# Attention block: mask placement in the row-max pass, timing of the PV matmuls, pass scheduling and tidying of semaphore names

A Trainium2 kernel in raw Bass, reviewed for correctness before it was run.

## The reference

~~~python
import numpy as np
import jax
import jax.numpy as jnp
def _softmax(x, axis=-1):
    return jax.nn.softmax(x, axis=axis)
def _gelu(x):
    return jax.nn.gelu(x, approximate=True)
def _silu(x):
    return jax.nn.silu(x)
def _sigmoid(x):
    return jax.nn.sigmoid(x)
def _layernorm(x, axis=-1, eps=1e-05):
    m = jnp.mean(x, axis=axis, keepdims=True)
    v = jnp.var(x, axis=axis, keepdims=True)
    return (x - m) / jnp.sqrt(v + eps)
def _scatter_add(tgt, idx, src, axis=0):
    return tgt.at[idx].add(src)
def _segment_sum(src, seg, n):
    return jax.ops.segment_sum(src, seg, n)
kernel_name = 'mk_prb_d1_jaxref_r4_c800f6'
def setup_inputs(seed: int=0):
    np.random.seed(seed)
    _w = jnp.asarray
    def _L0_attn_setup():
        import jax, jax.numpy as jnp
        import numpy as np
        B, S, D = (2, 512, 256)
        N_HEADS, N_KV_HEADS = (16, 4)
        HEAD_DIM = D // N_HEADS
        KV_GROUPS = N_HEADS // N_KV_HEADS
        ROPE_BASE = 10000.0
        def _apply_rope(t, cos, sin):
            t1, t2 = jnp.split(t, 2, axis=-1)
            return jnp.concatenate([t1 * cos - t2 * sin, t1 * sin + t2 * cos], axis=-1)
        key = jax.random.key(seed)
        ks = jax.random.split(key, 5)
        s = 0.02
        return {'x': jax.random.normal(ks[0], (B, S, D), dtype=jnp.float32), 'wq': jax.random.normal(ks[1], (D, D), dtype=jnp.float32) * s, 'wk': jax.random.normal(ks[2], (D, N_KV_HEADS * HEAD_DIM), dtype=jnp.float32) * s, 'wv': jax.random.normal(ks[3], (D, N_KV_HEADS * HEAD_DIM), dtype=jnp.float32) * s, 'wo': jax.random.normal(ks[4], (D, D), dtype=jnp.float32) * s}
    _L0_attn_in = _L0_attn_setup()
    def _L0_ffn_setup():
        import jax, jax.numpy as jnp
        import numpy as np
        B, N, D = (4, 512, 256)
        SPARSITY = 0.01
        key = jax.random.key(seed)
        k1, k2, k3 = jax.random.split(key, 3)
        x = jax.random.normal(k1, (B, N, D), dtype=jnp.float32)
        spatial = jax.random.normal(k2, (D, D), dtype=jnp.float32) * 0.02
        freq = jnp.fft.fft(spatial, axis=-1)
        k = int(D * SPARSITY)
        mag = jnp.abs(freq)
        kth = jax.lax.top_k(mag, k)[0][:, -1:]
        w_sparse = jnp.where(mag >= kth, freq, 0.0 + 0j)
        bias = jax.random.normal(k3, (D,), dtype=jnp.float32) * 0.01
        return {'x': x, 'w_freq_real': jnp.real(w_sparse).astype(jnp.float32), 'w_freq_imag': jnp.imag(w_sparse).astype(jnp.float32), 'bias': bias}
    _L0_ffn_in = _L0_ffn_setup()
    _d = {'L0_attn_x': _L0_attn_in['x'], 'L0_attn_wq': _L0_attn_in['wq'], 'L0_attn_wk': _L0_attn_in['wk'], 'L0_attn_wv': _L0_attn_in['wv'], 'L0_attn_wo': _L0_attn_in['wo'], 'L0_ffn_w_freq_real': _L0_ffn_in['w_freq_real'], 'L0_ffn_w_freq_imag': _L0_ffn_in['w_freq_imag'], 'L0_ffn_bias': _L0_ffn_in['bias']}
    _x0 = _d['L0_attn_x']
    _d['L0_attn_x'] = jax.random.normal(jax.random.fold_in(jax.random.key(seed), 1), (2, 2048, 256), dtype=_x0.dtype)
    del _x0
    return _d
def reference(L0_attn_x, L0_attn_wq, L0_attn_wk, L0_attn_wv, L0_attn_wo, L0_ffn_w_freq_real, L0_ffn_w_freq_imag, L0_ffn_bias):
    def _L0_attn_ref(x, wq, wk, wv, wo):
        import jax, jax.numpy as jnp
        import numpy as np
        B, S, D = (2, 512, 256)
        N_HEADS, N_KV_HEADS = (16, 4)
        HEAD_DIM = D // N_HEADS
        KV_GROUPS = N_HEADS // N_KV_HEADS
        ROPE_BASE = 10000.0
        def _apply_rope(t, cos, sin):
            t1, t2 = jnp.split(t, 2, axis=-1)
            return jnp.concatenate([t1 * cos - t2 * sin, t1 * sin + t2 * cos], axis=-1)
        Bx, Sx, Dx = x.shape
        q = (x @ wq).reshape(Bx, Sx, N_HEADS, HEAD_DIM)
        k = (x @ wk).reshape(Bx, Sx, N_KV_HEADS, HEAD_DIM)
        v = (x @ wv).reshape(Bx, Sx, N_KV_HEADS, HEAD_DIM)
        half = HEAD_DIM // 2
        inv_freq = 1.0 / ROPE_BASE ** (jnp.arange(0, half, dtype=jnp.float32) / half)
        pos = jnp.arange(Sx, dtype=jnp.float32)
        ang = pos[:, None] * inv_freq[None, :]
        cos = jnp.cos(ang)[:, None, :]
        sin = jnp.sin(ang)[:, None, :]
        q = _apply_rope(q, cos, sin)
        k = _apply_rope(k, cos, sin)
        k = jnp.broadcast_to(k[:, :, None, :, :], (Bx, Sx, KV_GROUPS, N_KV_HEADS, HEAD_DIM)).reshape(Bx, Sx, N_HEADS, HEAD_DIM)
        v = jnp.broadcast_to(v[:, :, None, :, :], (Bx, Sx, KV_GROUPS, N_KV_HEADS, HEAD_DIM)).reshape(Bx, Sx, N_HEADS, HEAD_DIM)
        scale = 1.0 / jnp.sqrt(jnp.float32(HEAD_DIM))
        scores = jnp.einsum('bshd,bthd->bhst', q, k) * scale
        causal = jnp.tril(jnp.ones((Sx, Sx), dtype=bool))
        scores = jnp.where(causal[None, None, :, :], scores, jnp.float32(-jnp.inf))
        attn = jax.nn.softmax(scores, axis=-1)
        out = jnp.einsum('bhst,bthd->bshd', attn, v).reshape(Bx, Sx, Dx)
        return out @ wo
    def _L0_ffn_ref(x, w_freq_real, w_freq_imag, bias):
        import jax, jax.numpy as jnp
        import numpy as np
        B, N, D = (4, 512, 256)
        SPARSITY = 0.01
        w = jax.lax.complex(w_freq_real, w_freq_imag)
        x_freq = jnp.fft.fft(x, axis=-1)
        y_freq = jnp.einsum('bnd,do->bno', x_freq, w)
        y = jnp.real(jnp.fft.ifft(y_freq, axis=-1))
        return y + bias
    x = L0_attn_x
    xn = _layernorm(x, axis=-1)
    x = x + _L0_attn_ref(xn, L0_attn_wq, L0_attn_wk, L0_attn_wv, L0_attn_wo) + _L0_ffn_ref(xn, L0_ffn_w_freq_real, L0_ffn_w_freq_imag, L0_ffn_bias)
    return x
_drawn_inputs = setup_inputs
def setup_inputs(seed=0):
    import zlib
    import numpy as np
    out = dict(_drawn_inputs(seed))
    spreads = {}
    factors = {'L0_attn_wq': 8.0,
     'L0_attn_wk': 8.0,
     'L0_attn_wv': 8.0,
     'L0_attn_wo': 8.0,
     'L0_ffn_bias': 27.383}
    for name, (base, spread) in spreads.items():
        noise = np.random.default_rng([zlib.crc32(name.encode()), seed]).standard_normal(out[name].shape)
        drawn = base * np.exp(spread * noise) if base else spread * noise
        out[name] = jnp.asarray(drawn.astype(out[name].dtype))
    for name, factor in factors.items():
        out[name] = (out[name] * factor).astype(out[name].dtype)
    return out
~~~

## The kernel before

This version passed the check below.

Parts that the change does not touch are left out, as marked.

~~~python
import concourse.bass as bass
from concourse import mybir
from contextlib import ExitStack
def attention_fourier_block(nc, x, wq, wk, wv, wo, w_re, w_im, bias, dft, rope, out):
    fp32 = mybir.dt.float32
    bf16 = mybir.dt.bfloat16
    ALU = mybir.AluOpType
    ACT = mybir.ActivationFunctionType
    AX = mybir.AxisListType
    P = 128
    NB, SEQ, D = x.shape
    KV = 4
    HD = wk.shape[1] // KV
    NH = D // HD
    R = NH // KV
    HALF = HD // 2
    TILES = SEQ // P
    CH = 512
    CT = CH // P
    NJ = SEQ // CH
    STEPS = NJ * KV
    QK = D + KV * HD
    QKV = QK + KV * HD
    KC = D // P
    PAIRS = TILES // 2
    ROWS = 3 * 2 * HD
    SHIFT = 2
    PARTS = 1024
    BLK = PARTS // P
    VW = 32
    LOADS = 12
    NEG = -1.0e30
    EPS = 1e-5
    CREDIT = 2
    PAIRED = 4
    FIRST = 1
    LOADED = 16
    QUADS = KV * NJ * (NJ + 1) // 2
    RING = 3
    USES = ((4, 4, 2, 2), (4, 4, 2, 1), (4, 4, 4, 1), (4, 4, 2, 2))
    BANKS = [16 * j + sum(USES[j]) for j in range(NJ)]
    x_v = x.rearrange("b (t p) d -> p (b t) d", p=P)
    out_v = out.rearrange("b (t p) d -> p (b t) d", p=P)
    scratch = nc.dram_tensor("parts_scratch", [NB * NJ, PARTS, CH], bf16, kind="Internal").ap()
    ctx = ExitStack()
    with ctx:
        def sb(name, shape, dt):
            return ctx.enter_context(nc.sbuf_tensor(name, shape, dt))
        def pb(name, shape, dt):
            return ctx.enter_context(nc.psum_tensor(name, shape, dt))
        def sem(name):
            return ctx.enter_context(nc.semaphore(name))
# ... lines 53 to 57 left out
        prob = share[:, 0:4096].rearrange("p (u r s) -> p u r s", u=2, r=R)
        oraw = share[:, 4096:12288].rearrange("p (n s) -> p n s", n=STEPS)
        pT = share[:, 0:4096].bitcast(bf16).rearrange("p (c k s) -> p c k s", c=2, k=BLK)
        W2 = 2 * QK
# ... lines 62 to 67 left out
        NT = 2
# ... lines 69 to 84 left out
        identb = sb("identb", [P, P], bf16)
        mask = sb("mask", [P, CH], fp32)
        maskb = sb("maskb", [P, P], bf16)
        o_n = sb("o_n", [P, 2, D], fp32)
# ... lines 89 to 92 left out
        std = sb("std", [P, NB * TILES], fp32)
        rstd = sb("rstd", [P, NB * TILES], fp32)
        tmp = sb("tmp", [P, NB * TILES], fp32)
        tmp2 = sb("tmp2", [P, NB * TILES], fp32)
        pmax = sb("pmax", [P, R, CT, NJ], fp32)
        smax = sb("smax", [P, R * CT], fp32)
        spart = sb("spart", [P, SHIFT, R * CT], bf16)
        spartT = sb("spartT", [P, SHIFT * R * CT], bf16)
        rl = sb("rl", [P, NH], fp32)
        psA = pb("psA", [P, 4, 512], fp32)
        psS = pb("psS", [P, RING, 512], fp32)
        psO = pb("psO", [P, 512], fp32)
        ps_parts = [psO[:, :].bitcast(bf16), psS[:, 2, :].bitcast(bf16)]
        S = {n: sem(n) for n in (
            "w_in", "bias_in", "table_in", "const_ready", "ones_ready", "negated", "wq_scaled", "t_acc", "t_copied", "m_acc", "m_copied",
            "bn_ready", "stat_ready", "var_ready", "std_ready", "newton", "rstd_ready",
            "xn_ready", "xn_transposed", "xnT_ready", "qkv_ready", "ffn_ready", "qk_ready", "v_ready",
            "ffn_copied", "base_ready", "bias_step", "bias_ready", "cos_ready", "sin_ready", "rot_ready", "part1_ready", "rest_ready",
            "part2_ready", "rot_half", "parts_ready", "parts_transposed", "partsT_ready", "parts_stored", "stacks_in",
            "a_scores", "a_reduced", "smax_ready", "spart1_ready", "spart2_ready", "spartT_ready", "shift_in",
            "scores_ready", "probs_ready", "diag_masked", "pv_done", "o_copied",
            "o_transposed", "rl_ready", "o_normed", "on_transposed", "onT_ready", "wo_done", "out_ready", "out_stored", "unit_seen", "stats_seen", "scores_seen", "batch_seen", "sp_seen")}
        x_in = [sem(f"x_in{c}") for c in range(NJ)]
        def quads_before(b, j, g):
            return b * QUADS + 2 * j * (j + 1) + g * (j + 1)
        def step_of(b, j, g):
            return b * STEPS + 4 * j + g
        def n_in_batch(j, g):
            return 4 * j + g
        def banks_before(b, j, g):
            return b * KV * sum(BANKS) + KV * sum(BANKS[:j]) + g * BANKS[j]
        def slots(engine, b, one):
            for j in range(NJ):
                low = 1 if j == 0 else 0
                high = KV - 1 if j == NJ - 1 else KV
                if low:
                    one(j, 0)
                with engine.Fori(low, high) as g:
                    one(j, g)
                if high < KV:
                    one(j, KV - 1)
        def on_pe(n):
            return n < 2 * KV
        def units(j):
            found, banks = [], 0
            for i in range(CT):
                part = [j * i + f for f in range(j)]
                part.insert(j // 2, TILES + i)
                for u in part:
                    diag = u - TILES if u >= TILES else None
                    count = R if diag is None else USES[j][diag]
                    banks += count
                    found.append((u if diag is None else CT * j + diag, 0 if diag is None else diag * P, count, banks, diag))
            return found
        def a_uses(j):
            full = [((2 * h, 2 * h + 1), i, q) for q in range(j) for i in range(CT) for h in range(2)]
            diag = [(range(R), 0, j), (range(R), 1, j)] + [((2 * h, 2 * h + 1), i, j) for i in (2, 3) for h in range(2)]
            order, taken = [], 0
            for k, use in enumerate(diag):
                upto = (k + 1) * len(full) // len(diag)
                order += full[taken:upto] + [use]
                taken = upto
            return order
        A_USES = [(n, m, len(a_uses(n // KV)), use) for n in range(STEPS) for m, use in enumerate(a_uses(n // KV))]
        ALL = len(A_USES)
        PRE = 2 * len(a_uses(0))
        SLACK = 3.0
        DIAG_A, DIAG_B = 0.1, 0.1
        def a_weight(v):
            heads, i, q = A_USES[v][3]
            return 1.0 if q < A_USES[v][0] // KV else len(heads) * (DIAG_A + (i + 1) / CT) / 2
        def b_weight(n, u):
            return DIAG_B + (1 - DIAG_B) * (1 - units(n // KV)[u][1] / CH)
        dates = []
        begins, total = 0.0, 0.0
        for n in range(STEPS):
            nq = n // KV + 1
            total += sum(a_weight(v) for v in range(ALL) if A_USES[v][0] == n)
            if n > 1:
                dates.append((begins - SLACK, total))
            begins += sum(b_weight(n, u) for u in range(4 * nq))
        plan = []
        at, done, spent = PRE, sum(a_weight(v) for v in range(PRE)), 0.0
        aim = done
        for n in range(STEPS):
            plan.append([])
            for u in range(4 * (n // KV + 1)):
                w = b_weight(n, u)
                rate = max([(need - aim) / max(date - spent, w) for date, need in dates if need > aim + 1e-9], default=0.0)
                aim += rate * w
                spent += w
                while at < ALL and done + a_weight(at) <= aim + 0.01:
                    done += a_weight(at)
                    at += 1
                plan[-1].append(at)
        assert at == ALL
        for n in range(1, STEPS):
            assert plan[n - 1][-1] > max(v for v in range(ALL) if A_USES[v][0] == n)
        def score_bank(tail, k):
            if tail:
                return psA[:, k % 5 - RING, :] if k % 5 >= RING else psS[:, k % 5, :]
            return psS[:, k % RING, :]
        EARLY = {2: (1,), 3: (1, 2)}
        def early(uses, k):
            return EARLY[min(uses, 3)].count(k) if uses >= 2 else 0
        PV_AT, PV_AT_TAIL = 2, 3
        block = ctx.enter_context(nc.Block())
        @block.sync
        def _(sp):
            def load_x(b):
                for c in range(NJ):
                    t0 = b * TILES + c * CT
                    sp.dma_start(x_sb[:, t0:t0 + CT, :], x_v[:, t0:t0 + CT, :]).then_inc(x_in[c], 16)
            def load_shift(b, n):
                sp.wait_ge(S["spartT_ready"], b * STEPS + n + 1 + FIRST)
                rows = q_st[ROWS:ROWS + SHIFT, n, :, :].rearrange("o r (i k s) -> o (r i) k s", i=CT, k=CT)
                for k in range(CT):
                    sp.dma_start(rows[:, :, k, :], spartT[32 * k:32 * (k + 1), :]).then_inc(S["shift_in"], 16)
            sp.dma_start(dft_sb, dft.rearrange("m (c p) n -> p m c n", p=P)).then_inc(S["table_in"], 16)
            sp.dma_start(wf[:, 0], w_re.rearrange("(c p) n -> p c n", p=P)).then_inc(S["table_in"], 16)
            sp.dma_start(wf[:, 1], w_im.rearrange("(c p) n -> p c n", p=P)).then_inc(S["table_in"], 16)
# ... lines 214 to 226 left out
            with sp.Fori(0, NB) as b:
                for c in range(NJ):
                    cc = b * NJ + c
                    sp.wait_ge(S["partsT_ready"], (cc + 1) * CT + CREDIT)
                    sp.dma_start(scratch[cc].rearrange("(k p) s -> p k s", p=P), pT[:, c % 2]).then_inc(S["parts_stored"], 16)
                    if c == NJ - 1:
# ... lines 233 to 239 left out
                    for row, part in enumerate((0, 1, 0, 1, 2, 0)):
                        sp.dma_start(k_st[row * HD:(row + 1) * HD, :, c * CH:(c + 1) * CH],
                                     scratch[cc, part * QK + D:(part + 1) * QK, :].rearrange("(g d) s -> d g s", g=KV)).then_inc(S["stacks_in"], 16)
                with sp.Fori(1, STEPS) as n:
                    load_shift(b, n)
                with sp.Fori(0, NJ) as j:
                    sp.wait_ge(S["out_ready"], b * TILES + j * CT + CT + CREDIT)
                    sp.dma_start(out_v[:, bass.ds(b * TILES + j * CT, CT), :], x_sb[:, bass.ds(b * TILES + j * CT, CT), :]).then_inc(S["out_stored"], 16)
            sp.wait_ge(S["out_stored"], NB * NJ * 16)
        @block.gpsimd
        def _(pool):
# ... lines 251 to 261 left out
            nc.gpsimd.affine_select(out=mask[:, :], in_=mask[:, :], compare_op=ALU.is_ge, fill=NEG, base=CH - P,
                                    pattern=[[-1, CH]], channel_multiplier=1).then_inc(S["const_ready"], 1)
            nc.gpsimd.affine_select(out=maskb[:, :], in_=maskb[:, :], compare_op=ALU.is_ge, fill=NEG, base=0,
                                    pattern=[[-1, P]], channel_multiplier=1).then_inc(S["const_ready"], 1)
            nc.gpsimd.memset(v_sb[:, :, :, HD:HD + 1], 1.0).then_inc(S["const_ready"], 1)
            pool.wait_ge(S["const_ready"], 12)
            nc.gpsimd.memset(k_st[ROWS:ROWS + SHIFT, :, :], -1.0).then_inc(S["ones_ready"], 1)
            pool.wait_ge(S["ones_ready"], 1)
            pool.sem_inc(S["base_ready"], PAIRED)
# ... lines 271 to 300 left out
        def _(act):
# ... lines 302 to 309 left out
            for m in range(2):
                for c in range(KC):
                    act.wait_ge(S["t_acc"], 2 * m + c + 1)
                    nc.scalar.activation(tT[:, m, c, :], psA[:, 2 * m + c, 0:D], ACT.Copy,
                                         scale=(1.0 if m == 0 else -1.0) / D).then_inc(S["t_copied"], 1)
            act.wait_ge(S["var_ready"], 1)
            nc.scalar.activation(std[:, 0:TILES], var[:, 0:TILES], ACT.Sqrt).then_inc(S["std_ready"], 1)
            act.wait_ge(S["w_in"], 80)
            for c in range(KC):
                act.wait_ge(S["m_acc"], c + 1)
                nc.scalar.activation(w_sb[:, c, QKV:QKV + D], psS[:, c, 0:D], ACT.Copy).then_inc(S["m_copied"], 1)
            with act.Fori(0, NB) as b:
                def body(kb, u, do_x, do_qk, do_t):
# ... lines 323 to 327 left out
                    if do_qk:
# ... lines 329 to 332 left out
                        for e in range(2):
                            act.wait_ge(S["qkv_ready"], 2 * p + e + 1)
                            nc.scalar.activation(v_sb[:, t + e:t + e + 1, :, 0:HD].rearrange("p o g d -> p (o g) d"),
                                                 psA[:, 2 * e, QK:QKV].rearrange("p (g d) -> p g d", g=KV), ACT.Copy).then_inc(S["v_ready"], 1)
                            nc.scalar.activation(qk_sb[:, par, e, :], psA[:, 2 * e, 0:QK], ACT.Copy).then_inc(S["qk_ready"], 1)
                            act.wait_ge(S["base_ready"], 2 * p - 2 + PAIRED)
                            act.wait_ge(S["ffn_ready"], 2 * p + e + 1 + PAIRED)
                            nc.scalar.activation(ffn_sb[:, par, e, :], psA[:, 2 * e + 1, 0:D], ACT.Copy).then_inc(S["ffn_copied"], 1)
                    if do_t:
                        p = b * PAIRS + kb + u - 3
# ... lines 343 to 355 left out
                def one(j, g):
                    tail = isinstance(g, int) and 4 * j + g == STEPS - 1
                    first = 4 * quads_before(b, j, g)
                    for u, (_, s0, count, banks, _) in enumerate(units(j)):
                        hp = R // count
                        w = CH - s0
                        act.wait_ge(S["pv_done"], first + u + 1)
                        for k in range(count):
                            bank = banks - count + k
# ... lines 365 to 372 left out
                copy_sums(STEPS - 1, (b + 1) * 4 * QUADS)
                act.wait_ge(S["var_ready"], b + 2)
                nc.scalar.activation(std[:, TILES:2 * TILES], var[:, TILES:2 * TILES], ACT.Sqrt).then_inc(S["std_ready"], 1)
                def onT(j, i):
                    t = b * TILES + 4 * j + i
                    act.wait_ge(S["on_transposed"], t + 1 + CREDIT)
                    act.wait_ge(S["wo_done"], t + 1)
                    nc.scalar.activation(o_nT[:, i % 2, :], psS[:, i % 2, 0:D], ACT.Copy).then_inc(S["onT_ready"], 1)
                with act.Fori(0, NJ) as j:
                    for i in range(CT):
                        onT(j, i)
        @block.vector
        def _(dve):
# ... lines 386 to 391 left out
            dve.wait_ge(S["table_in"], 48)
            nc.vector.tensor_scalar(wf[:, 2], wf[:, 0], -1.0, None, ALU.mult).then_inc(S["negated"], 1)
            def moments(batch, done):
                bt = slice(batch * TILES, (batch + 1) * TILES)
                for t in range(batch * TILES, (batch + 1) * TILES):
                    if t % CT == 0:
                        dve.wait_ge(x_in[t // CT % NJ], (batch + 1) * 16)
                    nc.vector.bn_stats(bn[:, t, :], x_sb[:, t, :]).then_inc(S["bn_ready"], 1)
                dve.wait_ge(S["bn_ready"], (done + 1) * TILES)
                dve.sem_inc(S["stats_seen"], 1)
                for t in range(batch * TILES, (batch + 1) * TILES):
                    nc.vector.bn_aggr(stat[:, t, :], bn[:, t, :]).then_inc(S["stat_ready"], 1)
                dve.wait_ge(S["stat_ready"], (done + 1) * TILES)
                dve.sem_inc(S["stats_seen"], 1)
                nc.vector.tensor_scalar(var[:, bt], stat[:, bt, 1], EPS, None, ALU.add).then_inc(S["var_ready"], 1)
            def newton(batch, done):
                bt = slice(batch * TILES, (batch + 1) * TILES)
                dve.wait_ge(S["std_ready"], done + 1)
                dve.sem_inc(S["stats_seen"], 1)
                nc.vector.reciprocal(tmp[:, bt], std[:, bt]).then_inc(S["newton"], 1)
                dve.wait_ge(S["newton"], 5 * done + 1)
                nc.vector.tensor_tensor(tmp2[:, bt], tmp[:, bt], tmp[:, bt], ALU.mult).then_inc(S["newton"], 1)
                dve.wait_ge(S["newton"], 5 * done + 2)
                nc.vector.tensor_tensor(std[:, bt], tmp2[:, bt], var[:, bt], ALU.mult).then_inc(S["newton"], 1)
                dve.wait_ge(S["newton"], 5 * done + 3)
                dve.sem_inc(S["stats_seen"], 1)
                nc.vector.tensor_scalar(tmp2[:, bt], std[:, bt], -0.5, 1.5, ALU.mult, ALU.add).then_inc(S["newton"], 1)
                dve.wait_ge(S["newton"], 5 * done + 4)
                nc.vector.tensor_tensor(rstd[:, bt], tmp[:, bt], tmp2[:, bt], ALU.mult).then_inc(S["newton"], 1)
            dve.wait_ge(S["bias_in"], 16)
            nc.vector.memset(bias_p[:, :], 0.0).then_inc(S["bias_step"], 1)
# ... lines 423 to 432 left out
            for c in range(KC):
                nc.vector.tensor_scalar(w_sb[:, c, 0:D].rearrange("p (g r d) -> p g r d", g=KV, r=R),
                                        wq_raw[:, c, :].rearrange("p (r g d) -> p g r d", g=KV, r=R),
                                        float(HD) ** -0.5, None, ALU.mult).then_inc(S["wq_scaled"], 1)
            newton(0, 0)
            with dve.Fori(0, NB) as b:
                dve.wait_ge(S["newton"], 5 * (b + 1))
                dve.sem_inc(S["stats_seen"], 1)
                def body(kb, u, do_n, do_r):
                    p = b * PAIRS + kb + u
                    def normalise(e):
# ... lines 444 to 446 left out
                        nc.vector.tensor_scalar(xn[:, u % 2, e, :], x_sb[:, bass.ds(t, 1), :].rearrange("p o n -> p (o n)"),
                                                stat[:, bass.ds(t, 1), 0:1].rearrange("p o n -> p (o n)"), rstd[:, bass.ds(t, 1)],
                                                ALU.subtract, ALU.mult).then_inc(S["xn_ready"], 1)
                    if not do_r:
                        if do_n:
                            normalise(0)
                            normalise(1)
                        return
                    q = p - 3
                    par = (u - 3) % 2
# ... lines 457 to 483 left out
                    nc.vector.tensor_tensor(part[2], rest, part[1], ALU.subtract).then_inc(S["parts_ready"], 1)
                for u in range(3):
                    body(0, u, True, False)
                body(0, 3, True, True)
                with dve.Fori(0, (PAIRS - 4) // 2) as kk:
                    for u in range(2):
                        body(kk * 2, u + 4, True, True)
                for u in range(3):
                    body(PAIRS, u, False, True)
                def reduce(v):
                    n, m, count, (heads, i, q) = A_USES[v]
                    two = 2 * (v % 2)
                    if m == 0:
                        dve.wait_ge(S["smax_ready"], b * STEPS + n + FIRST)
                    dve.wait_ge(S["a_scores"], b * ALL + v + 1)
                    if on_pe(n):
                        per = len(heads) // 2
                        first = heads[0]
                        w = (i + 1) * P
                        for k in range(1 if True else 0):
                            nc.vector.reduce_max(pmax[:, first:first + len(heads), i, q],
                                                 psA[:, two:two + 2, 0:per * w].rearrange("p o (h s) -> p (o h) s", h=per)
                                                 if per == 1 else psA[:, two:two + 2, 0:per * w].rearrange("p o (h s) -> p o h s", h=per),
                                                 AX.X).then_inc(S["a_reduced"], 1)
                    elif q == n // KV:
                        w = (i + 1) * P
                        per = len(heads) // 2
                        dve.sem_inc(S["scores_seen"], 1)
                        for k, r in enumerate(heads):
                            scores = psA[:, two + k // per, (k % per) * w:(k % per + 1) * w]
                            last = nc.vector.tensor_tensor_reduce(scores, scores, mask[:, CH - w:CH], 1.0, NEG,
                                                                  ALU.add, ALU.max, pmax[:, r, i, q:q + 1])
                        last.then_inc(S["a_reduced"], 1)
                    else:
                        nc.vector.reduce_max(pmax[:, heads[0]:heads[0] + 2, i, q], psA[:, two:two + 2, :], AX.X).then_inc(S["a_reduced"], 1)
                    if m == count - 1:
                        dve.wait_ge(S["a_reduced"], b * ALL + v + 1 + CREDIT)
                        shift(n, b * STEPS + n)
                def shift(nl, n):
                    dve.wait_ge(S["spart2_ready"], n + FIRST)
                    nc.vector.reduce_max(smax[:, :], pmax[:, :, :, 0:nl // KV + 1].rearrange("p r i q -> p (r i) q"), AX.X).then_inc(S["smax_ready"], 1)
                    dve.wait_ge(S["smax_ready"], n + 1 + FIRST)
                    dve.wait_ge(S["spartT_ready"], n + FIRST)
                    nc.vector.tensor_copy(spart[:, 0, :], smax[:, :]).then_inc(S["spart1_ready"], 1)
                    dve.wait_ge(S["spart1_ready"], n + 1 + FIRST)
                    nc.vector.tensor_tensor(spart[:, 1, :], smax[:, :], spart[:, 0, :], ALU.subtract).then_inc(S["spart2_ready"], 1)
                    dve.wait_ge(S["spart2_ready"], n + 1 + FIRST)
                    dve.wait_ge(S["shift_in"], n * 16 * CT + LOADED)
                    nc.vector.transpose(spartT[:, :], spart[:, :, :].rearrange("p k c -> p (k c)")).then_inc(S["spartT_ready"], 1)
                for v in range(PRE // 2):
                    reduce(v)
                for v in range(PRE // 2, PRE):
                    reduce(v)
                v = PRE
                for n in range(STEPS):
                    for u in range(4 * (n // KV + 1)):
                        while v < plan[n][u]:
                            reduce(v)
                            v += 1
                moments(1, b + 1)
                dve.wait_ge(S["base_ready"], (b + 1) * TILES + PAIRED)
                def norm(j, i):
                    t = b * TILES + 4 * j + i
                    dve.wait_ge(S["o_transposed"], t + 1)
                    o = psA[:, i % 2, :].rearrange("p (g r w) -> p g r w", g=KV, r=R)
                    dve.wait_ge(S["o_normed"], t + CREDIT)
                    nc.vector.reciprocal(rl[:, :].rearrange("p (g r o) -> p g r o", g=KV, o=1), o[:, :, :, HD:HD + 1]).then_inc(S["rl_ready"], 1)
                    dve.wait_ge(S["rl_ready"], t + 1)
                    dve.wait_ge(S["on_transposed"], t + 1)
                    nc.vector.tensor_tensor(o_n[:, i % 2, :].rearrange("p (r g d) -> p g r d", r=R, g=KV), o[:, :, :, 0:HD],
                                            rl[:, :].rearrange("p (g r o) -> p g r o", g=KV, o=1).broadcast_to([P, KV, R, HD]),
                                            ALU.mult).then_inc(S["o_normed"], 1)
                def add(j, i):
                    t = b * TILES + 4 * j + i
                    dve.wait_ge(S["wo_done"], t + 1 + CREDIT)
                    xt = x_sb[:, bass.ds(t, 1), :].rearrange("p o n -> p (o n)")
                    nc.vector.tensor_tensor(xt, psA[:, 2 + i % 2, 0:D], xt, ALU.add).then_inc(S["out_ready"], 1)
                for i in range(CT):
                    norm(0, i)
                    if i >= 2:
                        add(0, i - 2)
                with dve.Fori(1, NJ) as j:
                    for i in range(CT):
                        norm(j, i)
                        if i >= 2:
                            add(j, i - 2)
                        else:
                            add(j - 1, i + 2)
                newton(1, b + 1)
                for i in (2, 3):
                    add(NJ - 1, i)
        @block.tensor
        def _(pe):
# ... lines 577 to 580 left out
            pe.sem_inc(S["pv_done"], CREDIT)
            pe.sem_inc(S["on_transposed"], CREDIT)
            pe.sem_inc(S["wo_done"], CREDIT)
            pe.wait_ge(S["table_in"], 48)
            pe.wait_ge(S["negated"], 1)
            C, SN = range(NT)
# ... lines 587 to 605 left out
            with pe.Fori(0, NB) as b:
                def body(kb, u, do_x, do_qkv, do_t):
# ... lines 608 to 615 left out
                    if do_qkv:
# ... lines 617 to 619 left out
                        for e in range(2):
                            pe.wait_ge(S["qk_ready"], 2 * p + e + 1)
                            pe.wait_ge(S["v_ready"], 2 * p + e + 1)
                            for c in range(KC):
                                last = mm(psA[:, 2 * e, 0:QKV], xnT[:, par, e, c * P:(c + 1) * P], w_sb[:, c, 0:QKV], start=(c == 0), stop=(c == KC - 1))
                            last.then_inc(S["qkv_ready"], 1)
                            pe.wait_ge(S["ffn_copied"], 2 * p + e + 1)
                            mm(psA[:, 2 * e + 1, 0:D], ones[:, :], bias_p[:, :], start=True, stop=False)
                            for c in range(KC):
                                last = mm(psA[:, 2 * e + 1, 0:D], xnT[:, par, e, c * P:(c + 1) * P], w_sb[:, c, QKV:QKV + D], start=False, stop=(c == KC - 1))
                            last.then_inc(S["ffn_ready"], 1)
                    if do_t:
# ... lines 632 to 634 left out
                        for e in range(2):
                            pe.wait_ge(S["partsT_ready"], 2 * p + e + 1)
                            for k in range(BLK):
                                last = nc.tensor.transpose(ps_parts[e][:, k * P:(k + 1) * P], parts[:, par, e, k * P:(k + 1) * P], identb[:, :])
                            last.then_inc(S["parts_transposed"], 1)
                def a_scores(v):
                    n, m, _, (heads, i, q) = A_USES[v]
                    g = n % KV
                    w = (i + 1) * P if q == n // KV else CH
                    per = len(heads) // 2
                    if g == 0 and m == 0:
                        pe.wait_ge(S["stacks_in"], (b * NJ + n // KV + 1) * 16 * LOADS + LOADED)
                    pe.wait_ge(S["a_reduced"], b * ALL + v + 1)
                    for k, r in enumerate(heads):
                        last = mm(psA[:, 2 * (v % 2) + k // per, (k % per) * w:(k % per + 1) * w], q_st[0:ROWS, n, r, i * P:(i + 1) * P],
                                  k_st[0:ROWS, g, q * CH:q * CH + w], start=True, stop=not on_pe(n))
                        if on_pe(n):
                            last = mm(psA[:, 2 * (v % 2) + k // per, (k % per) * w + w - P:(k % per + 1) * w], identb[:, :], maskb[:, :],
                                      start=False, stop=True)
                    last.then_inc(S["a_scores"], 1)
                for k in range(PAIRS + 3):
                    if k == 1:
                        pe.wait_ge(S["out_ready"], b * TILES + CREDIT)
                    body(k - k % 4, k % 4, k < PAIRS, 1 <= k <= PAIRS, k >= 3)
                    if k == PAIRS:
                        for name in ("qk_ready", "v_ready", "ffn_copied"):
                            pe.wait_ge(S[name], (b + 1) * TILES + CREDIT)
                        for v in range(CREDIT):
                            a_scores(v)
                for v in range(CREDIT, PRE):
                    a_scores(v)
                pe.wait_ge(S["partsT_ready"], (b + 1) * TILES + CREDIT)
                def pv(j, g, u):
                    n = step_of(b, j, g)
                    tile, s0, _, banks, diag = units(j)[u]
                    if u == 0:
                        pe.wait_ge(S["o_copied"], n + FIRST)
                    if diag is not None:
                        pe.wait_ge(S["diag_masked"], 4 * n + diag + 1)
                    else:
                        pe.wait_ge(S["probs_ready"], banks_before(b, j, g) + banks + RING)
                    for r in range(R):
                        last = mm(psO[32 * r:32 * r + VW, s0:CH], v_sb[:, tile, g, :], prob[:, u % 2, r, s0:CH],
                                  start=(u == 0), stop=(u == 4 * j + 3), tile_position=(0, 32 * r))
                    last.then_inc(S["pv_done"], 1)
                def one(j, g):
                    n = step_of(b, j, g)
                    nl = n_in_batch(j, g)
                    tail = nl == STEPS - 1
                    v = PRE if nl == 0 else plan[nl - 1][-1]
                    before = banks_before(b, j, g)
                    pe.wait_ge(S["shift_in"], (n + 1) * 16 * CT + LOADED)
                    for u, (tile, s0, count, banks, _) in enumerate(units(j)):
                        hp = R // count
                        w = CH - s0
                        start = v
                        for k in range(count):
                            bank = banks - count + k
                            if not tail or bank < RING:
                                pe.wait_ge(S["probs_ready"], before + bank + 1)
                            elif bank < 5:
                                pe.wait_ge(S["a_reduced"], (b + 1) * ALL + CREDIT)
                            else:
                                pe.wait_ge(S["probs_ready"], before + bank - 1)
                            for h in range(hp):
                                last = mm(score_bank(tail, bank)[:, h * w:(h + 1) * w], k_st[0:ROWS + SHIFT, g, tile * P:(tile + 1) * P],
                                          q_st[0:ROWS + SHIFT, nl, k * hp + h, s0:CH], start=True, stop=True)
                            last.then_inc(S["scores_ready"], 1)
                            if k == min(count - 1, PV_AT_TAIL if tail else PV_AT):
                                if u > 0:
                                    pv(j, g, u - 1)
                                elif nl > 0:
                                    pv(*((j, g - 1, 4 * j + 3) if g > 0 else (j - 1, KV - 1, 4 * j - 1)))
                            for _ in range(early(plan[nl][u] - start, k)):
                                a_scores(v)
                                v += 1
                        while v < plan[nl][u]:
                            a_scores(v)
                            v += 1
                for n in range(STEPS):
                    one(n // KV, n % KV)
                pv(NJ - 1, KV - 1, TILES - 1)
                pe.wait_ge(S["o_copied"], (b + 1) * STEPS + FIRST)
                pe.wait_ge(S["a_reduced"], (b + 1) * ALL + CREDIT)
                def tr_o(j, i):
                    t = b * TILES + 4 * j + i
                    pe.wait_ge(S["o_normed"], t + 1)
                    for g in range(KV):
                        last = nc.tensor.transpose(psA[:, i % 2, g * P:(g + 1) * P],
                                                   oraw[:, 4 * j + g, i * P:(i + 1) * P], ident[:, :])
                    last.then_inc(S["o_transposed"], 1)
                def tr_n(j, i):
                    t = b * TILES + 4 * j + i
                    pe.wait_ge(S["o_normed"], t + 1 + CREDIT)
                    pe.wait_ge(S["onT_ready"], t + 1)
                    for c in range(KC):
                        last = nc.tensor.transpose(psS[:, i % 2, c * P:(c + 1) * P], o_n[:, i % 2, c * P:(c + 1) * P], ident[:, :])
                    last.then_inc(S["on_transposed"], 1)
                def project(j, i):
                    t = b * TILES + 4 * j + i
                    pe.wait_ge(S["onT_ready"], t + 1 + CREDIT)
                    pe.wait_ge(S["out_ready"], t + 1)
                    for c in range(KC):
                        last = mm(psA[:, 2 + i % 2, 0:D], o_nT[:, i % 2, c * P:(c + 1) * P], wo_sb[:, c, :], start=(c == 0), stop=(c == KC - 1))
                    last.then_inc(S["wo_done"], 1)
                for t in range(TILES + 2):
                    if t < TILES:
                        tr_o(t // CT, t % CT)
                    if 1 <= t <= TILES:
                        tr_n((t - 1) // CT, (t - 1) % CT)
                    if t >= 2:
                        project((t - 2) // CT, (t - 2) % CT)
_INS = ["L0_attn_x", "L0_attn_wq", "L0_attn_wk", "L0_attn_wv", "L0_attn_wo",
        "L0_ffn_w_freq_real", "L0_ffn_w_freq_imag", "L0_ffn_bias"]
def kernel(**inputs):
# ... lines 750 to 755 left out
    def give(name, a):
        arrays[name] = a
        args.append(nc.dram_tensor(name, a.shape, _mybir.dt.from_np(a.dtype), kind="ExternalInput").ap())
    for name in _INS:
        give(f"in_{name}", _np.ascontiguousarray(inputs[name]))
    N = 256
# ... lines 762 to 766 left out
    out = nc.dram_tensor("out_0", (2, 2048, 256), _mybir.dt.float32, kind="ExternalOutput").ap()
# ... lines 768 to 771 left out
~~~

## The change

The row-max pass should put the causal mask on the tensor engine only for diagonal blocks of the first eight steps, so full blocks get a plain matmul and a plain full-width max. The PV matmuls of a masked unit are issued one score bank later, which gives the masking engine time to finish before the tensor engine waits. The scheduler of the max pass gets half a unit of extra slack before the last step. Unused semaphores and a leftover loop and branch are removed.

~~~diff
--- before.py
+++ after.py
@@ -104,15 +104,16 @@
         psO = pb("psO", [P, 512], fp32)
         ps_parts = [psO[:, :].bitcast(bf16), psS[:, 2, :].bitcast(bf16)]
         S = {n: sem(n) for n in (
             "w_in", "bias_in", "table_in", "const_ready", "ones_ready", "negated", "wq_scaled", "t_acc", "t_copied", "m_acc", "m_copied",
-            "bn_ready", "stat_ready", "var_ready", "std_ready", "newton", "rstd_ready",
+            "bn_ready", "stat_ready", "var_ready", "std_ready", "newton",
             "xn_ready", "xn_transposed", "xnT_ready", "qkv_ready", "ffn_ready", "qk_ready", "v_ready",
             "ffn_copied", "base_ready", "bias_step", "bias_ready", "cos_ready", "sin_ready", "rot_ready", "part1_ready", "rest_ready",
             "part2_ready", "rot_half", "parts_ready", "parts_transposed", "partsT_ready", "parts_stored", "stacks_in",
             "a_scores", "a_reduced", "smax_ready", "spart1_ready", "spart2_ready", "spartT_ready", "shift_in",
             "scores_ready", "probs_ready", "diag_masked", "pv_done", "o_copied",
-            "o_transposed", "rl_ready", "o_normed", "on_transposed", "onT_ready", "wo_done", "out_ready", "out_stored", "unit_seen", "stats_seen", "scores_seen", "batch_seen", "sp_seen")}
+            "o_transposed", "rl_ready", "o_normed", "on_transposed", "onT_ready", "wo_done", "out_ready", "out_stored",
+            "unit_seen", "stats_seen", "scores_seen")}
         x_in = [sem(f"x_in{c}") for c in range(NJ)]
         def quads_before(b, j, g):
             return b * QUADS + 2 * j * (j + 1) + g * (j + 1)
         def step_of(b, j, g):
@@ -130,10 +131,11 @@
                 with engine.Fori(low, high) as g:
                     one(j, g)
                 if high < KV:
                     one(j, KV - 1)
-        def on_pe(n):
-            return n < 2 * KV
+        PE_MASKS = 2 * KV
+        def on_pe(n, q):
+            return q == n // KV and n < PE_MASKS
         def units(j):
             found, banks = [], 0
             for i in range(CT):
                 part = [j * i + f for f in range(j)]
@@ -154,23 +156,24 @@
                 taken = upto
             return order
         A_USES = [(n, m, len(a_uses(n // KV)), use) for n in range(STEPS) for m, use in enumerate(a_uses(n // KV))]
         ALL = len(A_USES)
+        SLACK = 3.0
+        LAST_SLACK = 0.5
         PRE = 2 * len(a_uses(0))
-        SLACK = 3.0
-        DIAG_A, DIAG_B = 0.1, 0.1
+        FIXED = 0.1
         def a_weight(v):
             heads, i, q = A_USES[v][3]
-            return 1.0 if q < A_USES[v][0] // KV else len(heads) * (DIAG_A + (i + 1) / CT) / 2
+            return 1.0 if q < A_USES[v][0] // KV else len(heads) * (FIXED + (i + 1) / CT) / 2
         def b_weight(n, u):
-            return DIAG_B + (1 - DIAG_B) * (1 - units(n // KV)[u][1] / CH)
+            return FIXED + (1 - FIXED) * (1 - units(n // KV)[u][1] / CH)
         dates = []
         begins, total = 0.0, 0.0
         for n in range(STEPS):
             nq = n // KV + 1
             total += sum(a_weight(v) for v in range(ALL) if A_USES[v][0] == n)
             if n > 1:
-                dates.append((begins - SLACK, total))
+                dates.append((begins - SLACK - (LAST_SLACK if n == STEPS - 1 else 0.0), total))
             begins += sum(b_weight(n, u) for u in range(4 * nq))
         plan = []
         at, done, spent = PRE, sum(a_weight(v) for v in range(PRE)), 0.0
         aim = done
@@ -192,11 +195,12 @@
             if tail:
                 return psA[:, k % 5 - RING, :] if k % 5 >= RING else psS[:, k % 5, :]
             return psS[:, k % RING, :]
         EARLY = {2: (1,), 3: (1, 2)}
+        PV_AT = 2
+        PV_LATE = 3
         def early(uses, k):
             return EARLY[min(uses, 3)].count(k) if uses >= 2 else 0
-        PV_AT, PV_AT_TAIL = 2, 3
         block = ctx.enter_context(nc.Block())
         @block.sync
         def _(sp):
             def load_x(b):
@@ -495,20 +499,15 @@
                     two = 2 * (v % 2)
                     if m == 0:
                         dve.wait_ge(S["smax_ready"], b * STEPS + n + FIRST)
                     dve.wait_ge(S["a_scores"], b * ALL + v + 1)
-                    if on_pe(n):
-                        per = len(heads) // 2
-                        first = heads[0]
-                        w = (i + 1) * P
-                        for k in range(1 if True else 0):
-                            nc.vector.reduce_max(pmax[:, first:first + len(heads), i, q],
-                                                 psA[:, two:two + 2, 0:per * w].rearrange("p o (h s) -> p (o h) s", h=per)
-                                                 if per == 1 else psA[:, two:two + 2, 0:per * w].rearrange("p o (h s) -> p o h s", h=per),
-                                                 AX.X).then_inc(S["a_reduced"], 1)
+                    w = (i + 1) * P
+                    per = len(heads) // 2
+                    if on_pe(n, q):
+                        nc.vector.reduce_max(pmax[:, heads[0]:heads[-1] + 1, i, q].rearrange("p (o h) -> p o h", h=per),
+                                             psA[:, two:two + 2, 0:per * w].rearrange("p o (h s) -> p o h s", h=per),
+                                             AX.X).then_inc(S["a_reduced"], 1)
                     elif q == n // KV:
-                        w = (i + 1) * P
-                        per = len(heads) // 2
                         dve.sem_inc(S["scores_seen"], 1)
                         for k, r in enumerate(heads):
                             scores = psA[:, two + k // per, (k % per) * w:(k % per + 1) * w]
                             last = nc.vector.tensor_tensor_reduce(scores, scores, mask[:, CH - w:CH], 1.0, NEG,
@@ -529,11 +528,9 @@
                     nc.vector.tensor_tensor(spart[:, 1, :], smax[:, :], spart[:, 0, :], ALU.subtract).then_inc(S["spart2_ready"], 1)
                     dve.wait_ge(S["spart2_ready"], n + 1 + FIRST)
                     dve.wait_ge(S["shift_in"], n * 16 * CT + LOADED)
                     nc.vector.transpose(spartT[:, :], spart[:, :, :].rearrange("p k c -> p (k c)")).then_inc(S["spartT_ready"], 1)
-                for v in range(PRE // 2):
-                    reduce(v)
-                for v in range(PRE // 2, PRE):
+                for v in range(PRE):
                     reduce(v)
                 v = PRE
                 for n in range(STEPS):
                     for u in range(4 * (n // KV + 1)):
@@ -646,10 +643,10 @@
                         pe.wait_ge(S["stacks_in"], (b * NJ + n // KV + 1) * 16 * LOADS + LOADED)
                     pe.wait_ge(S["a_reduced"], b * ALL + v + 1)
                     for k, r in enumerate(heads):
                         last = mm(psA[:, 2 * (v % 2) + k // per, (k % per) * w:(k % per + 1) * w], q_st[0:ROWS, n, r, i * P:(i + 1) * P],
-                                  k_st[0:ROWS, g, q * CH:q * CH + w], start=True, stop=not on_pe(n))
-                        if on_pe(n):
+                                  k_st[0:ROWS, g, q * CH:q * CH + w], start=True, stop=not on_pe(n, q))
+                        if on_pe(n, q):
                             last = mm(psA[:, 2 * (v % 2) + k // per, (k % per) * w + w - P:(k % per + 1) * w], identb[:, :], maskb[:, :],
                                       start=False, stop=True)
                     last.then_inc(S["a_scores"], 1)
                 for k in range(PAIRS + 3):
@@ -699,9 +696,10 @@
                             for h in range(hp):
                                 last = mm(score_bank(tail, bank)[:, h * w:(h + 1) * w], k_st[0:ROWS + SHIFT, g, tile * P:(tile + 1) * P],
                                           q_st[0:ROWS + SHIFT, nl, k * hp + h, s0:CH], start=True, stop=True)
                             last.then_inc(S["scores_ready"], 1)
-                            if k == min(count - 1, PV_AT_TAIL if tail else PV_AT):
+                            masked = units(j)[u - 1][4] is not None if u > 0 else j == 0
+                            if k == min(count - 1, PV_LATE if masked or tail else PV_AT):
                                 if u > 0:
                                     pv(j, g, u - 1)
                                 elif nl > 0:
                                     pv(*((j, g - 1, 4 * j + 3) if g > 0 else (j - 1, KV - 1, 4 * j - 1)))
~~~

## The check

The check is the build for the chip, then a run in the instruction-level simulator with its race detector on. The run must end, and the outputs must be finite and agree with the reference within bounds. The ways it can end:

A. it passes
B. a data race: two accesses to the same memory (SBUF, PSUM or DRAM) that nothing orders, a PSUM bank conflict among them
C. a semaphore race: a wait that different increments can meet, or an increment or clear that is not ordered with a wait and can change what the wait sees
D. deadlock or hang: instructions wait on each other for ever, whether the build finds the cycle, the simulator stops, or the run times out
E. NaN or inf turns up in an output or on the way
F. wrong values: finite, but they differ from the reference by more than the check allows
G. a read of memory that was never written or still holds another tile's data, or an access out of bounds
H. the build refuses the kernel: no space, an operand or instruction that the hardware rules do not allow, or a check of the builder such as low-precision accumulation
I. the chip stops the program with an error

## The review, before the run

Sizes: R=4, KV=4, NJ=4, STEPS=16, RING=3, CREDIT=2. `len(a_uses(j))` is 8j+6, so PRE is 12 and ALL is 288.

**Later PV and deadlock.** This place deserves the least trust. For units whose predecessor is diagonal, `pv` moves from k=2 to k=3 when count is 4. The old tail already used 3, but it proves little, because its banks 3 and 4 lie in psA and do not wait for an exp.
- With the ring of three, score k=3 waits `probs_ready >= before + bank + 1`. After the credit of 3 this means the exp of bank-3, which is k=0 of the same unit.
- ScalarE starts that unit after `act.wait_ge(S["pv_done"], first + u + 1)`. With the credit of 2, that needs `pv` up to u-2.
- `pv(u-2)` is issued inside unit u-1, at or before its last k, so it precedes this point in TensorE order. The chain closes.
- At j=0, u=0, the exp needs the `pv` of the previous step's unit 2, which is issued in unit 3 at k=1. This is also closed.
- The copy of psO on ScalarE is left out. It would block only if it stood ahead of the first exp of unit 0. The old code would then have stalled ScalarE at every step, so that placement is unlikely.
- `pv(0)` waits `o_copied` during unit 1. Issuing it after more scores only helps.

**One `pv` per unit.** `k == min(count - 1, ...)` holds for exactly one k with count 4, 2 or 1. `masked` reads index 4 of the unit tuple, which is `diag`, and diag 0 passes `is not None`. The last unit is diagonal only for j=0, as `else j == 0` says. The step from j=0 to j=1 keeps the old timing, which is harmless.

**Early max-pass matmuls now ahead of `pv`.** `a_scores(v)` waits for `reduce(v-2)`. VectorE's reduces and `shift` depend on `a_scores`, on their own results and on SyncE's `shift_in`. None of them waits for the `pv` that now stands behind `a_scores(v)`, so there is no cycle.

**psA banks.** Writer and reader alternate on `2 * (v % 2)`. Every branch of `reduce` still increments `a_reduced` exactly once. The full blocks of steps 4–7 now read all 512 columns, and `a_scores` writes all 512 because w is CH there.

**Mask predicate.** `on_pe(n, q)` is used alike for `stop=`, for the mask matmul and in `reduce`. A full block has `start=True, stop=True` and one head per bank. A diagonal block keeps its two-matmul group closed before the next head starts in that bank, so the clearing of written-bits over the bank does no harm.

**Shapes.** For four heads, `pmax[:, 0:4, i, q]` splits to [P,2,2] against [P,2,2,w]. For two heads it is [P,2,1] against [P,2,1,w]. Head k sits at bank k//per and position k%per, which matches the `(o h)` order. `heads[-1]` works on both the range and the tuples. Every pmax entry that `shift` reads is written.

**Plan.** At the last unit of step n-1, `date - spent` is below w, so `aim` reaches the need whether the slack is 3 or 3.5. Both asserts therefore hold. All 288 uses are issued before the tail takes psA banks 0 and 1, which still waits for `(b + 1) * ALL + CREDIT`. TensorE and VectorE walk v in the same order.

**Numerics.** The old code masked and truncated the full blocks of steps 4–7, so its shift was only a lower estimate. The new shift is the true maximum for those steps. Softmax does not depend on the shift, and the exponent range gets safer.

**Removed names.** `rstd_ready`, `batch_seen`, `sp_seen`, `PV_AT_TAIL` and `DIAG_A/B` have no remaining use in the visible code. A use in an omitted line would stop the build. `unit_seen`, `stats_seen` and `scores_seen` are kept. The merged `for v in range(PRE)` is the same sequence.

Chances: A 89%, B 2%, C 1%, D 4%, E 0.5%, F 1%, G 0.5%, H 2%, I 0%.

Forecast: A

## The result

The version passed the check.

## Which parts matter

Each of these was run through the same check:

- the change without its part at lines 108 to 108 (from `"bn_ready", "stat_ready", "var_ready", "std_ready", "newton", "rstd_re`) of the kernel before: passed the check

## Why

The version passed, which does not by itself show that each place below holds. The one run with a part left out keeps the old line 108, and with it the unused name `"rstd_ready"`. It also passed, which shows only that this name does not matter. No run isolates the mask predicate, the later `pv` or the new slack. The reasons below come from the code.

**Mask predicate.** `on_pe(n, q)` is `q == n // KV and n < PE_MASKS`. It stands in three places: the `stop=not on_pe(n, q)` of the score matmul, the `if` in front of the mask matmul, and the first branch of `reduce`. All three select the same blocks. A full block of steps 4 to 7 now has one matmul per head with `start=True` and `stop=True`, w = 512, and the reader is `psA[:, two:two + 2, :]`, also 512 columns. Had `reduce` taken the new predicate while `a_scores` kept the old one, the mask would still have been added to the last 128 columns of those blocks. The result could have been a lower shift, which softmax largely forgives, as in the version before. The opposite slip on a diagonal block, with no mask, could raise the shift above the true maximum; the causal masking of the probabilities rests on `diag_masked`.

**Shapes of the merged max.** A use of four heads gives per = 2 and i of 0 or 1, so per * w is at most 512. The output slice 0:4 splits into 2 × 2, bank by position. A use of two heads gives per = 1. Writer and reader agree, since `a_scores` puts head k in bank `k // per` at column `(k % per) * w`.

**psA reuse.** `a_scores(v)` waits for `a_reduced` at `b * ALL + v + 1`. With the credit of two, `reduce(v - 2)`, the last user of that bank pair, has finished. Every branch increments `a_reduced` exactly once per use. A second increment in any branch would have opened a bank pair too early.

**The later `pv`.** In TensorE order, score k = 3 of unit u now precedes `pv(u - 1)` where the preceding unit is diagonal. That score waits `S["probs_ready"], before + bank + 1`; with three ring credits the holder is the exp of k = 0 in unit u. ScalarE starts unit u after `act.wait_ge(S["pv_done"], first + u + 1)`, which with the credit of two needs `pv` only up to u - 2. TensorE issues `pv(u - 2)` in unit u - 1, earlier in its order. So this chain has no cycle. With a credit of one, ScalarE would have needed `pv(u - 1)` before the first exp, and score k = 3 would have waited for ever (not run).

For unit 0 of a step with j = 0 and g > 0, the previous step's last `pv` also moves behind score k = 3. ScalarE's copy of psO must then not stand in front of unit 0's first exp. The line that places it is left out; the pass shows that the order works.

**Exactly one `pv` per unit.** `k == min(count - 1, PV_LATE if masked or tail else PV_AT)` is met once for counts 4, 2 and 1, because `masked` does not depend on k.

**Plan.** `LAST_SLACK` only moves the last date earlier. In the last unit of step n - 1, `max(date - spent, w)` is w, so `aim` reaches the need. Both asserts passed in the build.

**Removed names.** A remaining use of `batch_seen`, `sp_seen` or `rstd_ready` would have failed on the lookup in `S`. The build finished.

The evidence does not settle whether the later `pv` or the slack saves time.

## On a chip

The pass gives no timing, so whether issuing `pv` after score k = 3 shortens the stall on the mask is open. On bank collisions, the page "PSUM — Partial Sum Buffer" of the Trainium skill asks for ordering by bank and quadrant. The code gives that for the changed reads of psA through `a_scores`, attached to the last matmul, and `a_reduced`, attached to the max that reads the banks; no chip run is shown.

## The review in hindsight

The forecast of A was right. The step that decided it was the chain for the later `pv`: score k = 3 waits for the exp of k = 0, that exp needs `pv` only up to u - 2, and TensorE issues that one in unit u - 1. The review worked this out with the real credits of three and two instead of leaning on the old tail, whose banks 3 and 4 follow another wait.

It also saw that the mask predicate has three users that must agree, and that the old treatment of full blocks in steps 4 to 7 had only lowered the shift.

One step rested on likelihood. A harmful position of the psO copy on ScalarE was judged "unlikely" because the old code would have stalled there. That argues from speed, not from order: a stall in the old order would still have been correct. The placing line is left out, so no printed line could close it; the 4% kept for D was a fair way to carry that doubt, and the run removed it.

## What to carry to other kernels

When an instruction moves later in one engine's queue, list every wait that it now stands behind. Follow each to its holder, with the initial credits counted in, and check that no holder needs the moved instruction, whether directly, through further waits or through what stands ahead of the holder in its own engine's queue. When a predicate is narrowed, find all its users on both the producing and the consuming engine and check that they select the same blocks and the same widths. A run that leaves out one part speaks only for that part.
